# A change to a kernel

A Trainium2 kernel in raw Bass. Each change is traced through the code before it is run; then its result is given, and at the end why.

## The inputs

From the reference program:

~~~python
kernel_name = 'mk_pixart_resid_d2_seqx_r2_3b6e33'
~~~

The reference program's inputs, by name, type and shape:

~~~text
x: float32 [4, 2048, 512]
ctx_1024: float32 [4, 77, 512]
condB_tau: float32 [4]
fside_BxS2_0: float32 [4, 77]
L0_xcond_Wq: float32 [512, 512]
L0_xcond_bq: float32 [512]
L0_xcond_Wk: float32 [512, 512]
L0_xcond_bk: float32 [512]
L0_xcond_Wv: float32 [512, 512]
L0_xcond_bv: float32 [512]
L0_xcond_Wo: float32 [512, 512]
L0_xcond_bo: float32 [512]
L0_ffn_Win: float32 [512, 64]
L0_ffn_bin_: float32 [64]
L0_ffn_W1: float32 [64, 16]
L0_ffn_b1: float32 [64, 16]
L0_ffn_W2: float32 [64, 16]
L0_ffn_b2: float32 [64]
L0_ffn_Wout: float32 [64, 512]
L0_ffn_bout: float32 [512]
L1_xcond_Wq: float32 [512, 512]
L1_xcond_bq: float32 [512]
L1_xcond_Wk: float32 [512, 512]
L1_xcond_bk: float32 [512]
L1_xcond_Wv: float32 [512, 512]
L1_xcond_bv: float32 [512]
L1_xcond_Wo: float32 [512, 512]
L1_xcond_bo: float32 [512]
L1_ffn_ln_w: float32 [512]
L1_ffn_ln_b: float32 [512]
L1_ffn_Wqkv: float32 [1536, 512]
L1_ffn_Wout_l: float32 [512, 512]
L1_ffn_rt_q: float32 [1, 512]
L1_ffn_rt_kv: float32 [1, 512]
L1_ffn_gamma: float32 [512]
L1_ffn_Wq: float32 [512, 512]
L1_ffn_Wkv: float32 [1024, 512]
L1_ffn_Wout_h: float32 [512, 512]
L1_ffn_null_kv: float32 [2, 8, 64]
L1_ffn_null_q: float32 [512]
~~~

## The kernel

This version passes the check below. Parts that the changes do not touch are left out, as marked.

~~~python
import math
from collections import deque
from contextlib import ExitStack
import concourse.bass as bass
from concourse import mybir
ALU = mybir.AluOpType
ACT = mybir.ActivationFunctionType
X = mybir.AxisListType.X
F = mybir.dt.float32
I32 = mybir.dt.int32
R = mybir.dt.float32r
B, S, D = 4, 2048, 512
NK = 77
NQ, NKV = 256, 512
NT = B * S // 128
NB = NT // 4
# ... lines 17 to 26 left out
    def tick(self, ins, name, by=1):
        if name not in self.sem:
            self.sem[name] = self.stack.enter_context(self.nc.semaphore(name))
            self.val[name] = 0
        ins.then_inc(self.sem[name], by)
        self.val[name] += by
        return (name, self.val[name])
    def need(self, eng, *tokens):
        for t in tokens:
            if t is None:
                continue
            if isinstance(t, list):
                self.need(eng, *t)
                continue
            name, v = t
            key = (str(eng.engine), name)
            if self.seen.get(key, 0) < v:
                eng.wait_ge(self.sem[name], v)
                self.seen[key] = v
    def all(self):
        return list(self.val.items())
class Slots:
    def __init__(self, n):
        self.reset(range(n) if isinstance(n, int) else n)
    def reset(self, ids):
        self.ready = deque((k, []) for k in ids)
    def take(self):
        assert self.ready, "taken before it was given back"
        return self.ready.popleft()
    def give(self, k, *toks):
        self.ready.append((k, list(toks)))
class Later:
    def __init__(self):
        self.q, self.turn = (deque(), deque()), 0
    def add(self, gen, which=0):
        self.q[which].append(gen)
        return gen
# ... lines 64 to 75 left out
    def finish(self, gen):
        while gen in self.q[0] or gen in self.q[1]:
            self.one(0 if gen in self.q[0] else 1)
# ... lines 79 to 85 left out
def build(nc, a, out, parts="ABC"):
    PE, V, A, G, SY = nc.tensor, nc.vector, nc.scalar, nc.gpsimd, nc.sync
    with ExitStack() as top:
        fl = Flow(nc, top)
        tick, need = fl.tick, fl.need
        def dram(name, shape):
            return nc.dram_tensor(name, shape, F, kind="Internal").ap()
        X3d = dram("x3_scratch", (B * S, D))
        X2d = dram("x2_scratch", (B * S, D))
        Yd = dram("y_scratch", (B * S, D))
        Vd = dram("v_scratch", (2, B, 16, NK, 33))
        cumd = dram("cum_scratch", (8, S))
# ... lines 98 to 100 left out
        def load(dst, src, name, eng=SY):
            return tick(eng.dma_start(dst, src), name, 16)
        sb = alloc(top)
        ps = top.enter_context(nc.psum_tensor("ps", [128, 8, 512], F))
# ... lines 105 to 109 left out
        cols = sb("cols", [128, 16])
        scol = sb("scol", [128, 2, NT])
        mvx = sb("mvx", [128, NT, 2])
# ... lines 113 to 116 left out
        idx = sb("idx", [128, 24], I32)
        idxs = sb("idxs", [128, 24], I32)
        st = sb("st", [128, 2, 4, 6])
# ... lines 120 to 123 left out
        xn = sb("xn", [128, 3, D])
        Xn = Slots(3)
        On = sb("On", [128, 2, D])
        Ons = Slots(2)
# ... lines 128 to 158 left out
        def turn4(src, t_src, give, dst, w_dst, name, lo=None):
            kt, w = Ts.take()
            need(PE, w, t_src, t_ident)
            for c in range(4):
                m = PE.transpose(ps[:, kt, 128 * c:128 * c + 128], src[:, 128 * c:128 * c + 128], ident[:, :])
            tok = tick(m, "pe." + name)
            give(tok)
            res = ps[:, kt, :].rearrange("p (c n) -> p c n", c=4)
            if lo is None:
                need(A, tok, w_dst)
                te = tick(A.copy(dst, res), "a." + name)
            else:
                need(A, tok, w_dst)
                th = tick(A.copy(dst, res), "a.hi")
                def low():
                    need(V, th, tok, w_dst)
                    te = tick(V.tensor_tensor(lo, res, dst.bitcast(F), ALU.subtract), "v.lo")
                    Ts.give(kt, te)
                    return te
                return low
            Ts.give(kt, te)
            return te
        def mms(outp, pairs, w):
            need(PE, w)
            for i, (l, r) in enumerate(pairs):
                m = PE.matmul(outp, l, r, start=(i == 0), stop=(i == len(pairs) - 1))
            return m
        def mms3(outp, parts, w, first=True, final=True):
            need(PE, w)
            for i, (lh, ll, rh, rl) in enumerate(parts):
                PE.matmul(outp, lh, rh, start=(first and i == 0), stop=False)
                PE.matmul(outp, lh, rl, start=False, stop=False)
                m = PE.matmul(outp, ll, rh, start=False, stop=(final and i == len(parts) - 1))
            return m
        with ExitStack() as pa:
# ... lines 194 to 197 left out
            xT = [sb(f"xT{i}", [128, 2, 4, D], R) for i in (0, 1)]
            OTp = [sb(f"OTp{i}", [128, 2, 4, 128], R) for i in (0, 1)]
            bq = sb("bq", [128, 2, 4])
            bo = sb("bo", [128, D])
            cF = sb("cF", [128, D])
# ... lines 203 to 236 left out
            xslot = {}
            def load_x(L, i):
                k, w = XBs.take()
                need(SY, w, x2_tok.get(i) if L else None)
                xslot[L, i] = k
                t_x[L, i] = load(XB[:, k, :, :], X2[i] if L else xin[i], f"ld.x{k}")
# ... lines 243 to 277 left out
            def setup_kv(L):
# ... lines 279 to 292 left out
                for b in range(B):
# ... lines 294 to 303 left out
                    tok2 = tick(SY.dma_start(Vd[L, b].rearrange("h k e -> k h e"), stage[:, :, :]), "st.V", 16)
# ... lines 305 to 308 left out
            def setup_rest():
                need(V, t_small)
                tok = tick(V.scalar_tensor_tensor(fcol[:, 8:16], fcol[:, 0:8], fcol[:, 24:25], fcol[:, 8:16],
                                                  ALU.mult, ALU.add), "v.setup")
                tok = tick(V.tensor_copy(b2t[:, :], fcol[0:64, 25:26].broadcast_to([64, 128])), "v.setup")
                km, w = Ms.take()
                need(PE, tok, t_small)
                tok = tick(mms(ps[:, km, :], [(b2t[:, :], Wout[0:64, :])], w), "pe.setup")
                need(V, tok)
                tok = tick(V.tensor_tensor(cF[:, :], ps[:, km, :], cF[:, :], ALU.add), "v.setup")
# ... lines 319 to 321 left out
            t_d = tick(V.tensor_scalar(dlt[:, :, :], dlt[:, :, :], 1.0 / math.sqrt(32.0), None, ALU.mult), "v.setup")
# ... lines 323 to 330 left out
            t_f = t_cF = setup_rest()
            QTs.give(1, split_w(Wo, QT[:, 1, :, :], "o", t_wo))
            split_w(Win, zx[:, :].rearrange("p (k m) -> p k m", k=4), "in", t_win)
            KVs = Slots(2)
            kv = {}
            def load_kv(L, b):
# ... lines 337 to 342 left out
                need(SY, w, t_zero, t_V[L])
                for c, i, k0, n, r0, c0 in SEGS:
                    tv = load(VB[k][r0:r0 + n, :, c, c0:c0 + 33],
                              Vd[L, b].rearrange("(g i) k e -> i k g e", i=4)[i, k0:k0 + n], "ld.VB")
# ... lines 347 to 351 left out
            def prep(L, i, row, t_row, proj):
                bk = blks[L, i]
                xb = XB[:, bk.x, :, :]
                k, t_rs = yield from ln_stats(lambda t: xb[:, t, :], lambda t: bk.ready[t])
                yield
                kx, w = XTs.take()
                ready = []
                def ln(t):
                    kn, tn = ln_apply(k, t, xb[:, t, :], t_rs, bk.ready[t])
                    need(G, tn, t_row)
                    ready.append(tick(G.tensor_tensor(xb[:, t, :], xb[:, t, :], row, ALU.add), "g.bias"))
                    return kn, tn
                nxt = ln(0)
                yield
                for t in range(4):
                    kn, tn = nxt
                    nxt = ln(t + 1) if t < 3 else None
# ... lines 369 to 376 stand in the diff
            def qproj(L):
                def go(bk, kx, te):
                    kq, wq_ = QTs.take()
                    for c in range(4):
                        km, w = Ms.take()
                        need(PE, te, t_w["q"])
                        tok = tick(mms3(ps[:, km, :], [(Wq[0][:, k, 128 * c:128 * c + 128],
                                                        Wq[1][:, k, 128 * c:128 * c + 128],
                                                        xT[0][:, kx, k, :], xT[1][:, kx, k, :])
# ... lines 386 to 391 left out
                    bk.q = (kq, tq)
                return go
            def ffn(bk, kx, te):
                ks, w1 = STs.take()
                km, w = Ms.take()
                need(PE, te, t_w["in"])
                tok = tick(mms3(ps[:, km, :], [(Win[0][:, k, :], Win[1][:, k, :], xT[0][:, kx, k, :], xT[1][:, kx, k, :])
# ... lines 399 to 406 left out
                for j in range(9):
                    if j < 8:
                        kh, w = Hs.take()
                        need(A, w)
                        th = tick(A.activation(hh[:, kh, :], sT[:, ks, :], ACT.Relu, bias=fcol[:, 8 + j:9 + j],
                                               scale=fcol[:, j:j + 1]), "a.relu")
                        new = (kh, th)
                    if j:
                        kh, t_h = old
                        need(V, t_h)
                        if j == 1:
                            ta = tick(V.tensor_scalar(acc, hh[:, kh, :], fcol[:, 16:17], None, ALU.mult), "v.acc")
                        else:
                            need(V, ta)
                            ta = tick(V.scalar_tensor_tensor(acc, hh[:, kh, :], fcol[:, 15 + j:16 + j], acc,
                                                             ALU.mult, ALU.add), "v.acc")
# ... lines 423 to 426 left out
                STs.give(ks, th)
                yield
                for t in range(4):
                    km, w = Ms.take()
                    need(PE, ta)
                    tok = tick(mms(ps[:, km, :], [(acc[:, 128 * t:128 * t + 128], Wout[:, :])], w), "pe.wout")
                    need(V, tok, bk.ready[t])
                    x = XB[:, bk.x, t, :]
                    bk.ready[t] = tick(V.tensor_tensor(x, ps[:, km, :], x, ALU.add), "v.x")
                    Ms.give(km, bk.ready[t])
                    yield
                free["acc"] = [tok]
                need(SY, bk.ready)
                x2_tok[bk.i] = tick(SY.dma_start(X2[bk.i], XB[:, bk.x, :, :]), f"st.x2{bk.i % 2}", 16)
# ... lines 441 to 443 left out
            def scores(t, gs):
                L, bk, b = t.L, t.bk, t.b
# ... lines 446 to 451 left out
                kq = bk.q[0]
                for g in gs:
                    kp, w = Ms.take()
                    need(PE, tk)
                    t.tq = tick(mms(ps[:, kp, 0:308], [(QT[:, kq, g, 128 * t.tl:128 * t.tl + 128],
                                                         KB[kb][:, g, :])], w), "pe.S")
# ... lines 458 to 464 left out
                if t.tl == 3:
# ... lines 466 to 468 left out
                tok = tick(V.tensor_reduce(mx[:, t.s, :], sv, X, ALU.max), "v.max")
                need(G, tok)
                t.sub = tick(G.tensor_tensor(sv, sv, last(mx[:, t.s, :], NK), ALU.subtract), "g.sub")
# ... lines 472 to 487 left out
            def pv(t, hf):
                kb, tk, tv = kv[t.L, t.b]
                if hf == 0:
                    t.o, t.wo_ = Ons.take()
# ... lines 492 to 504 left out
                tr = tick(V.reciprocal(rc[:, kr, :], ov[:, :, 32]), "v.rc")
                need(V, tr)
                t.on = tick(V.tensor_tensor(On[:, t.o, 256 * hf:256 * hf + 256].rearrange("p (h d) -> p h d", h=8),
                                            ov[:, :, 0:32], last(rc[:, kr, :], 32), ALU.mult), "v.On")
                Rc.give(kr, t.on)
                Ms.give(km, t.on)
                if hf == 0:
                    return
                free["PT"] = [tok]
                if t.lastkv:
# ... lines 515 to 522 stand in the diff
                    need(PE, w, t.te, t_w["o"])
                km = t.km
                m = mms3(ps[:, km, :], [(OTp[0][:, t.ot, c, :], OTp[1][:, t.ot, c, :], Wo[0][:, c, :], Wo[1][:, c, :])
                                        for c in (2 * part, 2 * part + 1)], None, part == 0, part == 1)
                if part == 0:
                    return
                tok = tick(m, "pe.Wo")
                OTs.give(t.ot, tok)
                bk = t.bk
                x = XB[:, bk.x, t.tl, :]
                need(V, tok, bk.ready[t.tl])
                tx = tick(V.tensor_tensor(x, ps[:, km, :], x, ALU.add), "v.x")
                Ms.give(km, tx)
                if t.L == 0:
                    bk.new[t.tl] = tx
                    if t.tl == 3:
                        bk.ready = bk.new
                    return
                n = 4 * bk.i + t.tl
                need(SY, tx, x3_tok.get(n - 8))
                x3_tok[n] = tick(SY.dma_start(X3d[128 * n:128 * n + 128, :], x), f"st.x3{n % 8}", 16)
                need(V, tx, free.get("sx"))
                tok = tick(V.bn_stats(sx[:, :], x), "v.sx")
                need(V, tok)
                tok = tick(V.bn_aggr(mvx[:, n, :], sx[:, :]), "v.sx")
                need(V, tok)
                tok = tick(V.tensor_scalar(vx[:, n:n + 1], mvx[:, n, 1:2], 1e-5, None, ALU.add), "v.sx")
                free["sx"] = [tok]
                need(G, tok, t_mhalf)
                t.rx = tick(G.tensor_tensor(rsx[:, n:n + 1], vx[:, n:n + 1], mhalf[:, 0:1], ALU.pow), "g.rx")
            def route_scores(t):
                if t.L == 0:
                    return
                n = 4 * t.bk.i + t.tl
                x = XB[:, t.bk.x, t.tl, :]
                need(V, t.rx, free.get("junk"), t_rt)
                ts = tick(V.tensor_scalar(zx[:, :], x, mvx[:, n, 0:1], rsx[:, n:n + 1], ALU.subtract, ALU.mult), "v.s")
                for r in range(2):
                    need(V, ts)
                    ts = tick(V.tensor_tensor_reduce(junk[:, :], zx[:, :], rt[:, r, :], 1.0, 0.0, ALU.mult, ALU.add,
# ... lines 563 to 565 left out
                t.bk.done += [x3_tok[n], ts]
                if t.tl == 3:
                    XBs.give(t.bk.x, *t.bk.done)
            x3_tok = {}
            units = [(L, i) for L in (0, 1) for i in range(NB)]
            for L, i in units:
                bk = blks[L, i] = Blk()
                bk.i, bk.new, bk.done = i, [None] * 4, []
            seq = []
            for L, i in units:
                for tl in range(4):
                    t = Tile()
                    t.L, t.bk, t.tl, t.b = L, blks[L, i], tl, i // 4
                    t.lastkv = tl == 3 and i % 4 == 3
                    seq.append(t)
            bg = Later()
            made, fed = {}, {}
            def queue_prep(L, i):
                if i % 4 == 0:
                    bg.add(load_kv(L, i // 4))
                blks[L, i].x = xslot[L, i]
                blks[L, i].ready = [t_x[L, i]] * 4
                made[L, i] = bg.add(prep(L, i, bo[:, :], t_bo, qproj(L)))
            def free_wkv():
                XBs.give(2, f_kv["k"])
                XBs.give(3, f_kv["v"])
                load_x(0, 2)
# ... lines 593 to 597 left out
            def new_q():
                k, t = wstage.pop()
                for c in range(4):
                    t_w["q"] = split(Wq[0][:, c, :], Wq[1][:, c, :], XB[:, k, c, :], t, ("pe.Q", fl.val["pe.Q"]))
                need(SY, t_w["q"], ("g.bias", fl.val["g.bias"]))
                t_bo[:] = [load(bo[:, :], a["bo1"], "ld.bo")]
                wstage.append((k, load(XB[:, k, :, :], a["wo1"], "ld.wo")))
                yield
# ... lines 606 to 610 left out
            wstage = []
            queue_prep(0, 0)
            bg.finish(made[0, 0])
            bg.add(setup_kv(1), 1)
            made_kv = bg.add(free_wkv(), 1)
            debt = 0.0
            def pieces():
                nonlocal debt
                debt += rate / 7
                while debt >= 1:
# ... lines 621 to 658 stand in the diff
                if p2 is not None:
                    otrans(p2)
                if p1 is not None:
                    ptrans(p1, 0)
                if cur is not None:
# ... lines 664 to 671 stand in the diff
                if p1 is not None:
                    ptrans(p1, 2)
                pieces()
                if p1 is not None:
                    ptrans(p1, 3)
                if p2 is not None:
                    wo(p2, 0)
# ... lines 679 to 685 stand in the diff
                if p1 is not None:
                    pv(p1, 0)
                pieces()
                if p1 is not None:
                    pv(p1, 1)
                if cur is not None:
                    softexp(cur)
                pieces()
                pieces()
                if n == 4 * (NB + 2):
                    assert len(wstage) == 0
            bg.drain()
            done = fl.all()
        for e in (PE, V, A, G, SY):
            need(e, done)
        if "B" not in parts:
            return
        with ExitStack() as pb:
# ... lines 704 to 756 stand in the diff
            Ms.give(km, t_bv)
            km, w = Ms.take()
# ... lines 759 to 765 stand in the diff
            t_bl = tick(V.tensor_scalar(bl[:, 0:4], ps[:, km, 0:4], 0.125, None, ALU.mult), "v.setup2")
# ... lines 767 to 773 stand in the diff
            need(V, tok)
            tok = tick(V.tensor_scalar(comb[:, :], comb[:, :], 1e-5, None, ALU.add), "v.setup2")
            need(G, tok)
            tok = tick(G.tensor_tensor(comb[:, :], comb[:, :], mhalf[:, 0:1].broadcast_to([128, NT]), ALU.pow), "g.comb")
            need(V, tok)
            t_comb = tick(V.tensor_tensor(comb[:, :], comb[:, :], rsx[:, :], ALU.mult), "v.setup2")
            xu = {"read": [], "tail": None}
            vt = {}
            blocks = {}
            def prep_b(bi):
                i = bi % 4
                o = {}
# ... lines 786 to 806 stand in the diff
                kq, wq_ = QUs.take()
# ... lines 808 to 814 stand in the diff
                                           scale=0.125), "a.Q")
                    Ms.give(km, tq)
                    yield
                kk, wk_ = KUs.take()
# ... lines 819 to 825 stand in the diff
                              "a.K")
                    Ms.give(km, tk)
                    yield
                need(G, tk, wk_)
                if i == 0:
                    te1 = tick(G.memset(KU[:, kk, :, 0:64], 0.0), "g.edge")
                else:
                    pk = blocks[bi - 1]["k"]
                    tick(G.tensor_copy(KU[:, pk, :, 576:640], KU[:, kk, :, 64:128]), "g.edge")
                    te1 = tick(G.tensor_copy(KU[:, kk, :, 0:64], KU[:, pk, :, 512:576]), "g.edge")
                    blocks[bi - 1]["tk"].append(te1)
                if i == 3:
                    te1 = tick(G.memset(KU[:, kk, :, 576:640], 0.0), "g.edge")
                o["tk"] = [tk, te1]
                o["q"], o["tq"], o["k"] = kq, tq, kk
                for j in range(5 if i == 3 else 4):
                    M = 128 if j < 4 else 64
# ... lines 843 to 849 stand in the diff
                                              ps[0:M, km, :].rearrange("p (h d) -> p h d", h=8),
                                              bvl[0:M, :].rearrange("p (h d) -> p h d", h=8), ALU.add), "v.V")
                    Ms.give(km, tv)
                    vt[bi // 4, 4 * i + j] = (kv_, tv)
                    yield
                xu["read"] = [tok]
            class W:
                pass
            def scores_b(t, p):
                o = blocks[t.n // 4]
                tl = t.n % 4
                if p == 0:
                    t.s, t.ws = Sws.take()
                w_s = t.ws
                which = 1 if t.n % 16 == 0 else 2 if t.n % 16 == 15 else 0
                ks, w = SPs.take()
                need(PE, w, o["tq"], o["tk"])
                for k in range(2):
                    c = 2 * p + k
                    for h in range(2):
                        m = PE.matmul(ps[:, 2 * ks + h, 256 * k:256 * k + 256],
                                      QU[64 * h:64 * h + 64, o["q"], c, 128 * tl:128 * tl + 128],
                                      KU[64 * h:64 * h + 64, o["k"], c, 128 * tl:128 * tl + 256],
                                      start=True, stop=True)
                t.tq = tick(m, "pe.S")
                need(V, t.tq, w_s, t_wl2)
                tok = tick(V.tensor_tensor(Sw[:, t.s, 1024 * p:1024 * p + 1024].rearrange("p (j n) -> p j n", j=4),
                                           ps[:, 2 * ks:2 * ks + 2, :].rearrange("p b (k n) -> p (b k) n", k=2),
                                           mid(msk[:, which, :], 4), ALU.add), "v.Sadd")
                SPs.give(ks, tok)
                if p == 0:
                    return
                if tl == 3:
                    QUs.give(o["q"], t.tq)
                    KUs.give(o["k"], t.tq)
                sv = Sw[:, t.s, :].rearrange("p (h n) -> p h n", h=8)
                need(V, tok)
                tok = tick(V.tensor_reduce(mw[:, t.s, :], sv, X, ALU.max), "v.max")
                need(G, tok)
                t.sub = tick(G.tensor_tensor(sv, sv, last(mw[:, t.s, :], 256), ALU.subtract), "g.sub")
            def exp_b(t):
                need(A, t.sub)
                t.exp = tick(A.activation(Sw[:, t.s, :], Sw[:, t.s, :], ACT.Exp), "a.exp")
            def ptrans_b(t, q):
                kt, w = Ts.take()
                need(PE, w, t.exp)
                for c in range(4):
                    o = 512 * q + 128 * c
                    m = PE.transpose(ps[:, kt, 128 * c:128 * c + 128], Sw[:, t.s, o:o + 128], ident[:, :])
                tok = tick(m, "pe.PT")
                if q == 3:
                    Sws.give(t.s, tok)
# ... lines 902 to 904 left out
            def pv_b(t, p):
                b, j = t.n // 16, t.n % 16
                v0, v1 = vt[b, j], vt[b, j + 1]
                if p == 0:
                    t.o, t.wo_ = Ons.take()
# ... lines 910 to 912 left out
                for jj in range(4):
                    bank, k = jj % 2, jj // 2
                    pos = 4 * p + 2 * bank + k
                    for ck, v in ((0, v0), (1, v1)):
                        m = PE.matmul(ps[:, km, 65 * jj:65 * jj + 65], PU[:, 2 * pos + ck, :],
                                      VU[:, v[0], 4 * p + jj, :], start=(ck == 0), stop=(ck == 1))
# ... lines 919 to 924 left out
                t.on = tick(V.tensor_tensor(On[:, t.o, 256 * p:256 * p + 256].rearrange("p (h d) -> p h d", h=4),
                                            ov[:, :, 0:64], last(rc[:, kr, 0:4], 64), ALU.mult), "v.On")
                Rc.give(kr, t.on)
                Ms.give(km, t.on)
# ... lines 929 to 931 left out
                VUs.give(v0[0], tok)
                if j == 15:
                    VUs.give(v1[0], tok)
            def wo_b(t, part):
                if part == 0:
                    t.km, w = Ms.take()
                    need(PE, w, t.te, t_wl2)
                km = t.km
                for c in (2 * part, 2 * part + 1):
                    m = PE.matmul(ps[:, km, :], OT[:, t.ot, c, :], Wlo[:, c, :], start=(c == 0), stop=(c == 3))
                if part == 0:
# ... lines 943 to 960 stand in the diff
                need(PE, w, s_tok, t_ident)
                tok = tick(PE.transpose(ps[:, kt, 0:128], scol[:, :, :].rearrange("p r n -> p (r n)"), ident[:, :]), "pe.rt")
                need(V, tok)
                tok = tick(V.tensor_copy(sr[:, :], ps[:, kt, 0:128]), "v.rt")
                Ts.give(kt, tok)
                need(V, tok)
                tok = tick(V.tensor_reduce(rcol[:, 0:1], sr[:, :], X, ALU.max), "v.rt")
                smax, na, M, part, lnv, T, cand, dd, sel = (rcol[:, i:i + 1] for i in (1, 2, 3, 4, 5, 6, 7, 8, 9))
                logk, kcol = cols[:, 4:5], cols[:, 5:6]
# ... lines 970 to 974 left out
                tok = tick(V.tensor_reduce(er[0:1, 0:8], ps[0:1, kt, 0:128].rearrange("o (g i) -> o g i", i=16), X,
# ... lines 976 to 986 left out
                tok2 = tick(V.tensor_scalar(na, logk, -1.0, math.log(S), ALU.mult, ALU.add), "v.rt")
                need(V, tok, tok2)
                yield
                for it in range(1, ITERS):
                    tok = tick(V.tensor_tensor(M, smax, na, ALU.min), "v.rt")
                    need(V, tok)
                    tok = tick(V.tensor_scalar(zr[:, :], sr[:, :], na, M, ALU.min, ALU.subtract), "v.rt")
                    need(A, tok)
                    yield
                    te = tick(A.activation(er[:, :], zr[:, :], ACT.Exp, accum_out=part), "a.rt")
                    yield
                    km, w = Ms.take()
                    need(PE, te, w)
# ... lines 1000 to 1005 left out
                    tok = tick(V.tensor_scalar(na, lnv, M, logk, ALU.add, ALU.subtract), "v.rt")
                    need(V, tok)
                tok = tick(V.tensor_scalar(zr[:, :], sr[:, :], na, None, ALU.subtract), "v.rt")
# ... lines 1009 to 1011 left out
                tok = tick(V.tensor_tensor(zr[:, :], zr[:, :], er[:, :], ALU.subtract), "v.rt")
# ... lines 1013 to 1018 left out
                for bit in range(29, -1, -1):
# ... lines 1020 to 1022 left out
                    tok = tick(V.tensor_scalar(zr[:, :], sr[:, :], cand, 0.0, ALU.is_ge, ALU.add, accum_out=part), "v.rt")
                    tok2 = tick(V.tensor_tensor(dd, cand, T, ALU.subtract), "v.rt")
# ... lines 1025 to 1032 left out
                    tok = tick(V.scalar_tensor_tensor(T, dd, sel, T, ALU.mult, ALU.add), "v.rt")
                need(V, tok)
                tok = tick(V.tensor_scalar(zr[:, :], sr[:, :], T, 0.0, ALU.is_gt, ALU.add, accum_out=rcol[:, 10:11]), "v.rt")
                tok = tick(V.tensor_scalar(er[:, :], sr[:, :], T, 0.0, ALU.is_equal, ALU.add, accum_out=rcol[:, 11:12]),
# ... lines 1037 to 1043 left out
                tok = tick(V.tensor_scalar(rcol[:, 12:13], ps[:, km, 0:1], -1.0, kcol, ALU.mult, ALU.add), "v.rt")
                need(V, tok)
                tok = tick(V.tensor_tensor(rcol[:, 13:14], rcol[:, 12:13], ps[:, km, 1:2], ALU.subtract), "v.rt")
                Ms.give(km, tok)
                yield
                t1 = tick(V.memset(cb[:, 128:256], 1.0), "v.rt")
                need(V, t1)
                tok = tick(V.tensor_tensor_scan(cb[:, 0:128], cb[:, 128:256], er[:, :], 0.0, ALU.mult, ALU.add), "v.rt")
                need(V, tok)
                tok = tick(V.tensor_scalar(cb[:, 0:128], cb[:, 0:128], rcol[:, 13:14], None, ALU.is_le), "v.rt")
                need(V, tok)
                tok = tick(V.tensor_tensor(er[:, :], er[:, :], cb[:, 0:128], ALU.mult), "v.rt")
# ... lines 1056 to 1058 left out
                tok = tick(V.tensor_tensor_scan(cb[:, 0:128], cb[:, 128:256], er[:, :], 0.0, ALU.mult, ALU.add), "v.rt")
                t1 = tick(V.tensor_scalar(zr[:, :], sr[:, :], -1.0, 1.0, ALU.mult, ALU.add), "v.rt")
# ... lines 1061 to 1065 left out
                tok = tick(PE.matmul(ps[:, km, 0:1], tri[:, :], cb[:, 127:128], start=True, stop=True), "pe.rt")
                need(V, tok)
                tok = tick(V.tensor_scalar(er[:, :], cb[:, 0:128], ps[:, km, 0:1], None, ALU.add), "v.rt")
                Ms.give(km, tok)
                need(SY, tok, tf)
                tick(SY.dma_start(cumd.rearrange("g (i n) -> (g i) n", i=16), er[:, :]), "st.rt", 16)
                t_f = tick(SY.dma_start(fd.rearrange("(p n) o -> p (n o)", n=128), zr[:, :]), "st.rt", 16)
                need(SY, t_f, tok)
                yield
                tb = []
# ... lines 1076 to 1093 stand in the diff
                    tok = tick(V.tensor_scalar(idxf[:, c0:c1], idxf[:, c0:c1], float(B * S * r), None, ALU.add), "v.idx")
                    need(V, tok)
                    tok = tick(V.tensor_copy(idxs[:, c0:c1], idxf[:, c0:c1]), "v.idx")
# ... lines 1097 to 1103 stand in the diff
            bg.drain()
            made = {1: bg.add(prep_b(1))}
            tiles = []
            for n in range(NT):
# ... lines 1108 to 1128 stand in the diff
                    p2.te = turn4(On[:, p2.o, :], p2.on, lambda tok: Ons.give(p2.o, tok), OT[:, p2.ot, :, :], w, "OT")
# ... lines 1130 to 1135 stand in the diff
                rt_.piece()
                if p1 is not None:
                    ptrans_b(p1, 1)
                bg.piece()
                rt_.piece()
                if p1 is not None:
                    ptrans_b(p1, 2)
                if p2 is not None:
                    wo_b(p2, 0)
                if p1 is not None:
                    ptrans_b(p1, 3)
                if p2 is not None:
                    wo_b(p2, 1)
                bg.piece()
                rt_.piece()
                if p1 is not None:
                    pv_b(p1, 0)
                bg.piece()
                rt_.piece()
                if p1 is not None:
                    pv_b(p1, 1)
                if cur is not None:
                    exp_b(cur)
                bg.piece()
                rt_.piece()
            bg.drain()
            rt_.drain()
            done = fl.all()
        for e in (PE, V, A, G, SY):
# ... lines 1165 to 1167 left out
        with ExitStack() as pc:
            sb = alloc(pc)
            OT = sb("OTh", [128, 2, 4, 128])
# ... lines 1171 to 1176 left out
            XH = sb("XH", [128, 6, D])
# ... lines 1178 to 1197 left out
            Bs, XHs, PHs, PTs, Qt, O2s, SHs, OHs = (Slots(2), Slots(6), Slots(3), Slots(2), Slots(2), Slots(2), Slots(3),
                                                    Slots(2))
# ... lines 1200 to 1215 left out
            def prep_c(b):
# ... lines 1217 to 1244 left out
                t_rs = tick(G.tensor_tensor(rsh[:, :], rsh[:, :], mhalf[:, 0:6], ALU.pow), "g.rstd")
# ... lines 1246 to 1264 left out
                for j, (kx, tg) in enumerate(slots):
                    kn, w = Xn.take()
                    need(V, w, t_n, tg)
                    tn = tick(V.tensor_scalar(xn[:, kn, :], XH[:, kx, :], ss[:, k, j:j + 1], None, ALU.mult), "v.rms")
                    XHs.give(kx, tn)
                    te = turn4(xn[:, kn, :], tn, lambda tok, kn=kn: Xn.give(kn, tok),
# ... lines 1271 to 1389 left out
            def out_c(g):
                o, k = hb[g.b], hb[g.b]["k"]
                ot, w = OTs.take()
                te = turn4(On[:, g.o, :], g.on, lambda tok: Ons.give(g.o, tok), OT[:, ot, :, :], w, "OT")
# ... lines 1394 to 1399 left out
                th = tick(V.scalar_tensor_tensor(oh[:, ko, :], ps[:, km, :], fg[:, k, g.qt:g.qt + 1], yg[:, k, g.qt, :],
# ... lines 1401 to 1410 left out
            bg = Later()
            bg.add(prep_c(0))
            bg.drain()
            made = {}
# ... lines 1415 to 1452 left out
def layout(inp, np):
# ... lines 1454 to 1457 left out
    for L in (0, 1):
# ... lines 1459 to 1485 left out
    cols = np.zeros((128, 16), np.float32)
# ... lines 1487 to 1525 left out
~~~

## The check

Each version is built for the chip and then run in the instruction-level simulator with its race detector on. The run must end, and the outputs must be finite and agree with the reference within bounds. A version can fail by a data race, a semaphore race, a deadlock, NaN or inf, wrong values, a read of memory that it has not written, or a refusal by the build. The simulator fills memory that was never written with NaN and refuses most reads of bytes that still belong to an earlier tile. The race detector takes semaphore waits and drains, with what follows from them, as order. Queue order serves between TensorE's matmuls and transposes, except in the row-tile case below; on another engine it does not order a compute instruction's write after an earlier compute instruction's read, whatever the distance. It also counts as data races, when nothing orders them, two engines on one PSUM bank and 32-partition quadrant, reads included; two matmuls from different row tiles of one tiling mode into one bank and quadrant; and two Pool instructions in which different Q7 cores both read or both write the same 16 partitions, the cores being counted from each operand's start partition. A wait on an engine's compute instruction covers its earlier compute instructions. Most reads of SBUF or PSUM bytes last written under another tensor's name are refused, padding included.

## Change 1, to the kernel above

~~~diff
--- before.py
+++ after.py
@@ -369,8 +369,8 @@
                     low = turn4(xn[:, kn, :], tn, lambda tok, kn=kn: Xn.give(kn, tok),
                                 xT[0][:, kx, :, 128 * t:128 * t + 128], w, "xT",
                                 xT[1][:, kx, :, 128 * t:128 * t + 128])
-                    yield
                     te = low()
+                    yield
                 bk.ready = ready
                 yield
                 yield from proj(bk, kx, te)
@@ -515,8 +515,8 @@
                     KVs.give(kb, tok, t.tq)
             def otrans(t):
                 t.ot, w = OTs.take()
-                t.low = turn4(On[:, t.o, :], t.on, lambda tok: Ons.give(t.o, tok), OTp[0][:, t.ot, :, :], w, "OT",
-                              OTp[1][:, t.ot, :, :])
+                t.te = turn4(On[:, t.o, :], t.on, lambda tok: Ons.give(t.o, tok), OTp[0][:, t.ot, :, :], w, "OT",
+                             OTp[1][:, t.ot, :, :])()
             def wo(t, part):
                 if part == 0:
                     t.km, w = Ms.take()
@@ -621,38 +621,35 @@
                     debt -= 1
                     bg.piece()
             for n in range(len(seq) + 3):
-                rate = 9.5 if n < 4 * (NB + 1) else 4.5
+                rate = 8.5 if n < 4 * (NB + 1) else 3.5
                 cur = seq[n] if n < len(seq) else None
                 p1 = seq[n - 1] if 1 <= n <= len(seq) else None
                 p2 = seq[n - 2] if 2 <= n < len(seq) + 2 else None
                 if n >= 3:
                     route_scores(seq[n - 3])
                 if cur is not None:
+                    L, i = cur.L, cur.bk.i
                     if cur.tl == 0:
-                        L, i = cur.L, cur.bk.i
                         bg.finish(made[L, i])
-                        if (L, i) == (0, 1):
-                            bg.finish(made_kv)
-                        if (L, i - 2) in fed:
-                            bg.finish(fed[L, i - 2])
-                        if L == 1 and i < 2:
-                            bg.finish(fed[0, NB - 2 + i])
-                        if (L, i) == (0, NB - 2):
+                        if (L, i) == (0, NB - 1):
+                            bg.finish(fed[NB - 3])
+                            load_x(1, 0)
+                            bg.add(new_q())
+                        elif (L, i) == (1, 0):
+                            bg.finish(fed[NB - 2])
+                            load_x(1, 1)
+                        if n // 4 + 1 < len(units):
+                            queue_prep(*units[n // 4 + 1])
+                    elif cur.tl == 2 and L == 0 and 1 <= i <= NB - 2:
+                        bg.finish(made_kv if i == 1 else fed[i - 2])
+                        if i < NB - 2:
+                            load_x(0, i + 2)
+                        else:
                             k, w = XBs.take()
                             need(SY, w)
                             wstage.append((k, load(XB[:, k, :, :], a["wq1"], "ld.wq")))
-                        elif (L, i) == (0, NB - 1):
-                            load_x(1, 0)
-                            bg.add(new_q())
-                        elif L == 0 and i:
-                            load_x(0, i + 2)
-                        elif L == 1 and i == 0:
-                            load_x(1, 1)
-                        elif L == 1 and i + 1 < NB and i >= 1 and (1, i + 1) not in xslot:
-                            load_x(1, i + 1)
-                        nxt = units[n // 4 + 1] if n // 4 + 1 < len(units) else None
-                        if nxt:
-                            queue_prep(*nxt)
+                    elif cur.tl == 3 and L == 1 and i + 2 < NB:
+                        load_x(1, i + 2)
                     scores(cur, (0,))
                 if cur is not None:
                     scores(cur, (1,))
@@ -664,8 +661,6 @@
                     scores(cur, (2,))
                 if p1 is not None:
                     ptrans(p1, 1)
-                if p2 is not None:
-                    p2.te = p2.low()
                 if cur is not None:
                     scores(cur, (3,))
                 pieces()
@@ -679,7 +674,7 @@
                     wo(p2, 1)
                     if p2.L == 0 and p2.tl == 3:
                         i = p2.bk.i
-                        fed[0, i] = bg.add(prep(0, i, cF[:, :], t_cF, ffn), 1)
+                        fed[i] = bg.add(prep(0, i, cF[:, :], t_cF, ffn), 1)
                         if i == NB - 1:
                             new_o()
                 pieces()
@@ -704,53 +699,62 @@
             sb = alloc(pb)
             OT = sb("OT", [128, 2, 4, 128])
             Ts, Ms = Slots((4, 5)), Slots((6, 7))
-            Wl = sb("Wl", [128, 4, 3 * D])
+            Wl = [sb(f"Wl{i}", [128, 4, 3 * D], R) for i in (0, 1)]
+            xU = [sb(f"xU{i}", [128, 4, 576], R) for i in (0, 1)]
             Wlo = sb("Wlo", [128, 4, D])
             bl = sb("bl", [128, 8])
             bvl = sb("bvl", [128, D])
             msk = sb("msk", [128, 3, 256])
             nulq = sb("nulq", [128, D])
             lnwb = sb("lnwb", [128, 8])
-            XL = sb("XL", [128, 12, D])
-            xU = sb("xU", [128, 4, 576])
-            QU = sb("QU", [128, 3, 4, D])
-            KU = sb("KU", [128, 3, 4, 640])
-            VU = sb("VU", [128, 12, 8, 65])
+            XL = sb("XL", [128, 6, D])
+            XY = sb("XY", [128, 3, D])
+            QU = sb("QU", [128, 2, 4, D])
+            KU = sb("KU", [128, 2, 4, 640])
+            VU = sb("VU", [128, 11, 8, 65])
             Sw = sb("Sw", [128, 2, 2048])
             PU = sb("PU", [128, 16, 128])
             mw = sb("mw", [128, 2, 8])
             yo = sb("yo", [128, 2, D])
             route = sb("route", [128, 4, 128])
             sr, zr, er = route[:, 0, :], route[:, 1, :], route[:, 2, :]
-            junk2 = route[:, :, :].rearrange("p a b -> p (a b)").bitcast(mybir.dt.uint8)
+            Jk = route[:, :, :].rearrange("p a b -> p (a b)").bitcast(mybir.dt.uint8)[:, 0:512]
             rcol = sb("rcol", [128, 16])
             comb = sb("comb", [128, NT])
             idxf = sb("idxf", [128, 24])
-            cb = sb("cb", [128, S])
-            QUs, KUs, VUs, Sws, SPs, Yos = Slots(3), Slots(3), Slots(12), Slots(2), Slots(2), Slots(2)
+            cb = sb("cb", [128, 512])
+            idx4 = sb("idx4", [128, 24, 4])
+            QUs, KUs, VUs, Sws, SPs, Yos = Slots(2), Slots(2), Slots(11), Slots(2), Slots(2), Slots(2)
             free = {"PU": []}
-            load(Wl[:, :, :], a["wqkv"], "ld.wl")
+            raw = [t[:, :, :, :].rearrange("p s c n -> p (s c n)")[:, o:o + 3 * D] for t in (QU, KU)
+                   for o in (0, 3 * D)]
+            t_raw = [load(raw[k], a["wqkv"][:, k, :], f"ld.wl{k}", A) for k in range(4)]
+            for k in (0, 1):
+                QUs.take()
+                KUs.take()
             load(lnwb[:, :], a["lnwb"], "ld.wl")
             t_wl = load(grp[:, :], a["c_grp"], "ld.wl")
+            xt = {}
+            xy, xyfree = {}, {}
+            def load_xl(n, *w):
+                need(SY, *w)
+                xt[n] = load(XL[:, n % 6, :], X3d[128 * n:128 * n + 128, :], f"ld.xl{n % 6}")
+            def load_xy(n):
+                need(SY, xyfree.get(n - 3))
+                xy[n] = load(XY[:, n % 3, :], X3d[128 * n:128 * n + 128, :], f"ld.xy{n % 3}")
+            for n in range(6):
+                load_xl(n)
             load(Wlo[:, :, :], a["wlo"], "ld.wl2")
             load(msk[:, :, :], a["c_mask"], "ld.wl2")
             load(tri[:, :], a["c_tri"], "ld.wl2")
             t_wl2 = load(nulq[:, :], a["nulq"], "ld.wl2")
-            xt = {}
-            xlfree = {}
-            def load_xl(n):
-                k = n % 12
-                need(SY, xlfree.get(n - 12))
-                xt[n] = load(XL[:, k, :], X3d[128 * n:128 * n + 128, :], f"ld.xl{k}")
-            for n in range(8):
-                load_xl(n)
             tz = tick(V.memset(VU[:, :, :, :], 1.0), "v.setup2")
             need(V, t_wl)
             for k in range(4):
                 tl_ = tick(V.tensor_copy(Sw[:, 0, 128 * k:128 * k + 128], lnwb[:, 4 + k:5 + k].broadcast_to([128, 128])), "v.setup2")
             km, w = Ms.take()
-            need(PE, tl_, t_wl)
-            tok = tick(mms(ps[:, km, :], [(Sw[:, 0, 128 * k:128 * k + 128], Wl[:, k, 2 * D:3 * D]) for k in range(4)], w),
+            need(PE, tl_, t_wl, t_raw)
+            tok = tick(mms(ps[:, km, :], [(Sw[:, 0, 128 * k:128 * k + 128], raw[k][:, 2 * D:3 * D]) for k in range(4)], w),
                        "pe.setup2")
             need(V, tok)
             t_bv = tick(V.tensor_copy(bvl[:, :], ps[:, km, :]), "v.setup2")
@@ -759,7 +763,7 @@
             need(PE, w)
             for c in range(8):
                 for k in range(4):
-                    m = PE.matmul(ps[:, km, c:c + 1], Wl[:, k, 128 * c:128 * c + 128], lnwb[:, 4 + k:5 + k],
+                    m = PE.matmul(ps[:, km, c:c + 1], raw[k][:, 128 * c:128 * c + 128], lnwb[:, 4 + k:5 + k],
                                   start=(k == 0), stop=(k == 3))
             tok = tick(m, "pe.setup2")
             need(V, tok)
@@ -767,7 +771,14 @@
             t_bl = tick(V.tensor_copy(bl[:, 4:8], ps[:, km, 4:8]), "v.setup2")
             Ms.give(km, t_bl)
             for k in range(4):
-                t_wls = tick(V.tensor_scalar(Wl[:, k, :], Wl[:, k, :], lnwb[:, k:k + 1], None, ALU.mult), "v.setup2")
+                need(A, t_raw, t_wl)
+                th = tick(A.mul(Wl[0][:, k, :], raw[k], lnwb[:, k:k + 1]), "a.setup2")
+                need(V, t_raw, th)
+                t_wls = tick(V.scalar_tensor_tensor(Wl[1][:, k, :], raw[k], lnwb[:, k:k + 1],
+                                                    Wl[0][:, k, :].bitcast(F), ALU.mult, ALU.subtract), "v.setup2")
+            for k in (0, 1):
+                QUs.give(k, t_wls, tok)
+                KUs.give(k, t_wls, tok)
             tok = tick(V.tensor_tensor(comb[:, :], rsx[:, :], rsx[:, :], ALU.mult), "v.setup2")
             need(V, tok)
             tok = tick(V.tensor_tensor(comb[:, :], comb[:, :], mvx[:, :, 1], ALU.mult), "v.setup2")
@@ -786,21 +797,27 @@
                 blocks[bi] = o
                 need(G, xu["read"], xu["tail"])
                 if i == 0:
-                    t_tail = tick(G.memset(xU[:, :, 0:64], 0.0), "g.tail")
+                    for x in xU:
+                        t_tail = tick(G.memset(x[:, :, 0:64].bitcast(F), 0.0), "g.tail")
                 else:
-                    t_tail = tick(G.tensor_copy(xU[:, :, 0:64], xU[:, :, 512:576]), "g.tail")
+                    for x in xU:
+                        t_tail = tick(G.tensor_copy(x[:, :, 0:64], x[:, :, 512:576]), "g.tail")
                 def ln(n):
                     kn, w = Xn.take()
                     need(V, w, t_comb, xt[n])
-                    return kn, tick(V.tensor_scalar(xn[:, kn, :], XL[:, n % 12, :], mvx[:, n, 0:1], comb[:, n:n + 1],
-                                                    ALU.subtract, ALU.mult), "v.lnapply")
+                    tn = tick(V.tensor_scalar(xn[:, kn, :], XL[:, n % 6, :], mvx[:, n, 0:1], comb[:, n:n + 1],
+                                              ALU.subtract, ALU.mult), "v.lnapply")
+                    if n + 6 < NT:
+                        load_xl(n + 6, tn)
+                    return kn, tn
                 nxt = ln(4 * bi)
                 yield
                 for t in range(4):
                     kn, tn = nxt
                     nxt = ln(4 * bi + t + 1) if t < 3 else None
                     te = turn4(xn[:, kn, :], tn, lambda tok, kn=kn: Xn.give(kn, tok),
-                               xU[:, :, 64 + 128 * t:192 + 128 * t], [t_tail] + xu["read"], "xT")
+                               xU[0][:, :, 64 + 128 * t:192 + 128 * t], [t_tail] + xu["read"], "xT",
+                               xU[1][:, :, 64 + 128 * t:192 + 128 * t])()
                     yield
                 xu["tail"] = te
                 yield
@@ -808,7 +825,9 @@
                 for c in range(4):
                     km, w = Ms.take()
                     need(PE, te, t_wls)
-                    tok = tick(mms(ps[:, km, :], [(Wl[:, k, 128 * c:128 * c + 128], xU[:, k, 64:576])
+                    tok = tick(mms3(ps[:, km, :], [(Wl[0][:, k, 128 * c:128 * c + 128],
+                                                    Wl[1][:, k, 128 * c:128 * c + 128],
+                                                    xU[0][:, k, 64:576], xU[1][:, k, 64:576])
                                                    for k in range(4)], w), "pe.Q")
                     need(A, tok, wq_, t_bl)
                     tq = tick(A.activation(QU[:, kq, c, :], ps[:, km, :], ACT.Identity, bias=bl[:, c:c + 1],
@@ -819,7 +838,9 @@
                 for c in range(4):
                     km, w = Ms.take()
                     need(PE, w)
-                    tok = tick(mms(ps[:, km, :], [(Wl[:, k, D + 128 * c:D + 128 * c + 128], xU[:, k, 64:576])
+                    tok = tick(mms3(ps[:, km, :], [(Wl[0][:, k, D + 128 * c:D + 128 * c + 128],
+                                                    Wl[1][:, k, D + 128 * c:D + 128 * c + 128],
+                                                    xU[0][:, k, 64:576], xU[1][:, k, 64:576])
                                                    for k in range(4)], w), "pe.K")
                     need(A, tok, wk_)
                     tk = tick(A.activation(KU[:, kk, c, 64:576], ps[:, km, :], ACT.Identity, bias=bl[:, 4 + c:5 + c]),
@@ -843,7 +864,8 @@
                     kv_, wv_ = VUs.take()
                     km, w = Ms.take()
                     need(PE, te, t_tail)
-                    tok = tick(mms(ps[0:M, km, :], [(xU[:, k, 128 * j:128 * j + M], Wl[:, k, 2 * D:3 * D])
+                    tok = tick(mms3(ps[0:M, km, :], [(xU[0][:, k, 128 * j:128 * j + M], xU[1][:, k, 128 * j:128 * j + M],
+                                                      Wl[0][:, k, 2 * D:3 * D], Wl[1][:, k, 2 * D:3 * D])
                                                      for k in range(4)], w), "pe.V")
                     need(V, tok, wv_, t_bv, tz)
                     tv = tick(V.tensor_tensor(VU[0:M, kv_, :, 0:64],
@@ -943,18 +965,18 @@
                     return
                 tok = tick(m, "pe.Wo")
                 OTs.give(t.ot, tok)
-                x = XL[:, t.n % 12, :]
-                need(V, tok)
+                x = XY[:, t.n % 3, :]
+                need(V, tok, xy[t.n])
                 ty = tick(V.tensor_tensor(x, ps[:, km, :], x, ALU.add), "v.y")
                 Ms.give(km, ty)
                 need(SY, ty)
-                t_st = tick(SY.dma_start(Yd[128 * t.n:128 * t.n + 128, :], x), f"st.y{t.n % 12}", 16)
+                t_st = tick(SY.dma_start(Yd[128 * t.n:128 * t.n + 128, :], x), f"st.y{t.n % 3}", 16)
                 ko, w = Yos.take()
                 need(G, ty, w, t_wl2)
                 to = tick(G.tensor_tensor(yo[:, ko, :], x, nulq[:, :], ALU.add), "g.yo")
                 need(SY, to)
                 Yos.give(ko, tick(SY.dma_start(out[128 * t.n:128 * t.n + 128, :], yo[:, ko, :]), f"st.o{ko}", 16))
-                xlfree[t.n] = [t_st, to]
+                xyfree[t.n] = [t_st, to]
             idx_tok = {}
             def routing():
                 kt, w = Ts.take()
@@ -1076,18 +1098,24 @@
                 for g in range(8):
                     r, b = g // 4, g % 4
                     need(SY, tb)
-                    tl_ = load(cb[:, :], cumd[g:g + 1, :].broadcast_to([128, S]), "ld.cb")
-                    yield
-                    for j in range((2, 4)[r]):
-                        c = (2 * b + j) if r == 0 else (8 + 4 * b + j)
-                        need(V, tl_)
-                        tok = tick(V.tensor_scalar(Jk, cb[:, :], cols[:, j:j + 1], 0.0, ALU.is_le, ALU.add,
-                                                   accum_out=idxf[:, c:c + 1]), "v.idx")
+                    for q in range(4):
+                        need(SY, tb)
+                        tl_ = load(cb[:, :], cumd[g:g + 1, 512 * q:512 * q + 512].broadcast_to([128, 512]), "ld.cb")
+                        yield
+                        yield
+                        for j in range((2, 4)[r]):
+                            c = (2 * b + j) if r == 0 else (8 + 4 * b + j)
+                            need(V, tl_)
+                            tok = tick(V.tensor_scalar(Jk, cb[:, :], cols[:, j:j + 1], 0.0, ALU.is_le, ALU.add,
+                                                       accum_out=idx4[:, c, q:q + 1]), "v.idx")
+                            need(V, tok)
+                            if j % 2:
+                                yield
                         tb = [tok]
-                        need(V, tok)
-                        yield
                     c0 = 2 * b if r == 0 else 8 + 4 * b
                     c1 = c0 + (2, 4)[r]
+                    tok = tick(V.tensor_reduce(idxf[:, c0:c1], idx4[:, c0:c1, :], X, ALU.add), "v.idx")
+                    need(V, tok)
                     tok = tick(V.tensor_scalar(idxf[:, c0:c1], idxf[:, c0:c1], float(S * b), None, ALU.add), "v.idx")
                     need(V, tok)
                     tick(V.tensor_copy(idx[:, c0:c1], idxf[:, c0:c1]), "v.idx")
@@ -1097,7 +1125,6 @@
                     tb.append(tok)
                     idx_tok[0] = tok
                     yield
-            Jk = junk2
             bg, rt_ = Later(), Later()
             rt_.add(routing())
             bg.add(prep_b(0))
@@ -1108,21 +1135,14 @@
                 t = W()
                 t.n = n
                 tiles.append(t)
-            for n in range(8, 9):
-                load_xl(n)
             for n in range(NT + 2):
                 cur = tiles[n] if n < NT else None
                 p1 = tiles[n - 1] if 1 <= n <= NT else None
                 p2 = tiles[n - 2] if n >= 2 else None
                 if cur is not None:
-                    if n % 4 == 2:
-                        bi = (n + 2) // 4
-                        if bi < NB:
-                            bg.finish(made[bi])
-                        if bi + 1 < NB:
-                            made[bi + 1] = bg.add(prep_b(bi + 1))
-                    if n + 9 < NT:
-                        load_xl(n + 9)
+                    if n % 4 == 3 and n // 4 + 1 < NB:
+                        bg.finish(made[n // 4 + 1])
+                    load_xy(n)
                     scores_b(cur, 0)
                 if p2 is not None:
                     p2.ot, w = OTs.take()
@@ -1130,6 +1150,8 @@
                 rt_.piece()
                 if cur is not None:
                     scores_b(cur, 1)
+                    if n % 4 == 3 and n // 4 + 2 < NB:
+                        made[n // 4 + 2] = bg.add(prep_b(n // 4 + 2))
                 if p1 is not None:
                     ptrans_b(p1, 0)
                 bg.piece()
~~~

### Trace

1. Hunks in order.
 - `prep`: `te = low()` moves before the `yield`.
 - `otrans`: calls the low half at once into `t.te`; `p2.low()` goes.
 - Main loop of A: rates fall; `load_x`, `wq1` staging and the `finish` calls move to other tiles; `fed` is keyed by `i`.
 - B allocations: `Wl` and `xU` become float32r hi/lo pairs; `XL` 6, new `XY` 3, `QU`/`KU` 2, `VU` 11, `cb` 512 wide, new `idx4`, `Jk` 512 bytes.
 - B setup: raw weights staged in `QU`/`KU`, then split.
 - `prep_b`: split transposes, `mms3`, two tail copies, `load_xl` inside `ln`.
 - `wo_b`: residual taken from `XY`.
 - Routing: `cumd` counted in four quarters.
 - B loop: `prep_b` is queued at n%4==3.

2. Immediate low half. `turn4` takes `kt`; A waits `tok, w_dst`, V waits `th, tok, w_dst`, then `Ts.give(kt, te)`. PE's next user of the bank waits the V token, and V had waited `th`, so A's read is covered too. `wo` waits `t.te`, which covers both halves of `OTp`. `Ts` is now held for less time.

3. XB slots in A. Slots 0 to 3 are inferred from `XBs.give(2..)`, `give(3..)`. `free_wkv` gives 2 and 3, and x2 takes one. At i=1, tl=2 (n=6) x3 takes the other. At i=2, n=10, `finish(fed[0])`: `fed[0]` was made at n=5, when p2=seq[3]. Loads for i=1..13 cover x3..x15. At i=14, n=58, `fed[12]` (made n=53) is finished; 13, 14, 15 are live and wq1 takes the fourth. At n=60 `fed[13]` (made n=57) is finished before `load_x(1,0)`; at n=64 `fed[14]` (made n=61) before `load_x(1,1)`. Each take has a give, if the ffn's left-out tail gives its slot.

4. Layer 1. At n=67 `load_x(1,2)` needs a slot: x(1,0), x(1,1), x(0,15) and the wo1 stage hold four. `new_o()` runs at n=65 and the assert on `wstage` supports its emptying the stage; its lines are left out. At n=71, x(1,0) was given by `route_scores(seq[67])` at n=70. Each later load follows the same way. `queue_prep(1,2)` at n=68 finds the slot set at n=67.

5. Does `queue_prep(0,2)` at n=4 find `xslot[0,2]`? The old line `bg.finish(made_kv)` ran at n=4; now it runs at n=6. The slot is set by `free_wkv`, behind `setup_kv(1)` on queue 1. Iterations 0 to 3 pass roughly 4·8.5·6/7 = 29 pieces with six calls each, shared with `prep(0,1)`, whose printed yields are of the order of a dozen. The yields of `setup_kv` and the rule of `piece` are left out, so this closes only as likely; a miss would be a KeyError at build.

6. B space. Changed tensors before, per partition: 24576+24576+9216+24576+30720+24960+8192 = 146816 bytes. After: `Wl` 49152, `xU` 18432, `XL` 12288, `XY` 6144, `QU` 16384, `KU` 20480, `VU` 22880, `cb` 2048, `idx4` 384: 148192. Growth is 1376. The other printed B tensors: `OT` 4096, `Wlo` 8192, `bvl` 2048, `msk` 3072, `nulq` 2048, `Sw` 16384, `PU` 8192, `yo` 4096, `route` 2048, small ones 544: 50720. B is 198912. Top-level tensors with printed sizes add 11712: `xn` 6144, `On` 4096, `mvx` and `scol` 512 each, and 448 in `cols`, `idx`, `idxs`, `st`. That makes 210624 against about 208 KiB, the usable size the Trainium skill's SBUF page gives. About 2,200 bytes remain for the unseen ones, among them `ident`, `grp`, `tri`, `rsx`, `mhalf`. Three 512-byte squares plus one 256-byte row make 1792. Tight, not shown to overflow.

7. Raw staging. `QU` has 4096 floats, `KU` 5120; slices 0:1536 and 1536:3072 fit. Loads go to names `ld.wl0..3`, after every engine waited `done`. PE waits `t_raw`; A waits `t_raw, t_wl`; V waits `t_raw, th`. Slots return with `t_wls, tok`; `tok` is still the second `pe.setup2`, since no line between reassigns it. V's last instruction waited A's last `th`. The first `QU` and `KU` writes wait `wq_` and `wk_`. `A.mul` with a [128,1] operand matches the per-partition scale that the ScalarE page describes.

8. `xU`. G waits `xu["read"]` and `xu["tail"]`, and copies columns 512:576 of both halves; A and V wait `t_tail`, the later of the two Pool instructions. All operands start at partition 0, so no Q7 cores cross. PE waits `te, t_wls`, then `t_tail`. The `mms3` tuples give Wh·xh + Wh·xl + Wl·xh for Q and K, and the same products with the sides exchanged for V. The fp32 memset into float32r bytes writes 0.0, the same bits in either dtype; whether the builder objects is not stated.

9. `XL`. `ln(n)` waits `xt[n]`, then SY waits `tn` before loading n+6 into slot n%6. Prep 0 applies 0..3 and loads 6..9; prep 1 uses 4..7; the last load is 63. Each semaphore's earlier value was waited by V before the next load, so counts do not mix.

10. `XY`. At iteration n `load_xy(n)` waits `xyfree[n-3]`, set by `wo_b` of tile n-3 in iteration n-1; it holds the store and the Pool read. V waits `xy[t.n]` before the add. n=3 waits tile 0, and n=63 waits tile 60.

11. `QU`/`KU` with two slots. Blocks 0 and 1 hold both. At n=3 `finish(made[1])` precedes the scores, so the right edge of block 0 is in its `tk`; `scores_b(cur,1)` gives block 0's slots, and only then is `prep_b(2)` added. The Pool read of `KU[pk,512:576]` precedes `te1`, which PE waits before the `t.tq` used in the give. Last: n=59 finishes block 15.

12. `VU` with 11. At n=4k+3 `pv_b` of tiles through 4k+1 has given its slots. Ordinary: 8-2+4 = 10. With the five-tile block in any of the three places: 9-2+4 = 11 or 8-2+5 = 11. Exactly enough, without counting later frees.

13. Routing. `Jk` is bytes 0:512 of `route`, which is `sr`. Its last readers lie before the `er`/`zr` stores that SY waits before `ld.cb`, and V waits that load. Each quarter's reload waits `tb`, its last reader. `idx4` columns c0..c1, all q, are written and waited before `tensor_reduce`; the four counts sum to the full count. `cb`'s scans use columns 0:256 only.

14. Weighing. No certain fault was found. The possible ones are build-time: the missing `xslot[0,2]`, SBUF space, and the builder's view of float32r writes. The riskiest new access is the reuse of staged `QU`/`KU`, closed by `QUs.give(k, t_wls, tok)` and its partner. The forecast is a pass.

Verdict before the run: it passes the check (chance of passing: 77 in 100).

### Result

The version failed with a semaphore race.

~~~text
SemaphoreRace: PE (I-21108) waits for semaphore $168 ld.wl2 >= 16, which can be met by Activation (I-21083) (incremented it to 16) and also by SP (I-21096) (incremented it to 80): on hardware the wait may pass after either.
~~~

## Trying a fix

The message says that PE (I-21108) waits for `ld.wl2` >= 16, which the Activation load (I-21083) can meet, and SP (I-21096) too. The changed line names the raw loads `f"ld.wl{k}"`, so `raw[2]` ticks `ld.wl2` to 16. That name already belongs to SP's loads of `Wlo`, `msk`, `tri` and `nulq`, which carry it to 16 + 4·16 = 80. `need(PE, tl_, t_wl, t_raw)` asks for 16. SP's increments are ordered neither after that wait nor after Activation's load, so they could release PE before `raw[2]` has landed. Step 7 listed the names and missed this. The `t_raw` waits of A and V are exposed likewise. The repair needs a separate semaphore: a new prefix serves all waiters without ordering SP's loads behind the raw ones. No other new printed load or store name collides.

~~~diff
--- before.py
+++ after.py
@@ -729,5 +729,5 @@
             raw = [t[:, :, :, :].rearrange("p s c n -> p (s c n)")[:, o:o + 3 * D] for t in (QU, KU)
                    for o in (0, 3 * D)]
-            t_raw = [load(raw[k], a["wqkv"][:, k, :], f"ld.wl{k}", A) for k in range(4)]
+            t_raw = [load(raw[k], a["wqkv"][:, k, :], f"ld.wraw{k}", A) for k in range(4)]
             for k in (0, 1):
                 QUs.take()
~~~

Each raw load now has a semaphore that one transfer alone raises, so 16 means its data landed. `t_wl2` becomes 64, met only by SP's four loads. One semaphore more is needed, while `XL` and the stores of `Yd` use fewer than before. The build went through, which eases the trace's doubts about `xslot` and space. What remains is a later fault hidden behind this one, in `prep_b`, `XY` or the quartered routing; the recount found none. Chance of passing: 82 in 100.

The patched version passed the check.

The run confirms that the shared name was the fault and that nothing hidden behind it fails this check; the patched version was not run on a chip. The patch cures the fault: each raw load has its own semaphore, and `t_wl2` counts only SP's four loads. It gives up neither an overlap nor a part of the change. The try says that the repair needs a separate semaphore, which is stricter than the rule: making SP wait for the raw loads before it issues its four loads on `ld.wl2` would order their increments too, but it would give up that overlap. The reordering in the first phase and the `VU` count passed only together with the rest.

## Why change 1 failed

The deciding rule is settled for waits on at least a count that only DMAs raise: an increment that the wait did not count is safe only when it is ordered after the wait or after the increments that the wait counted.

Before the change, the weights came in through `load(Wl[:, :, :], a["wqkv"], "ld.wl")` on the same queue as `lnwb` and `grp`. `t_wl` stood at the total of all three loads, so no uncounted increment could meet it.

A chip is exposed too: the Trainium skill's DMA page says that DMAs in flight on one semaphore can satisfy a wait before the data has landed, with stale reads observed. PE, ScalarE or VectorE could then take bytes of `raw[2]` that have not landed (not run).

The trace in hindsight. Step 7 went wrong: it took "PE waits `t_raw`" as proof of arrival without asking whether its four names were new. Expanding the format and comparing it with the printed `load(Wlo[:, :, :], a["wlo"], "ld.wl2")` would have shown the clash, since `if name not in self.sem` makes equal strings share one semaphore.

Step 9 did ask whether counts of one semaphore mix, but only for the `XL` loads. Step 14's "No certain fault was found" falls with step 7, and so does its view that `QUs.give(k, t_wls, tok)` and its partner close the reuse: for `KU` slot 0, which holds `raw[2]`, `t_wls` descends from the ambiguous wait. The recounted byte totals of step 6 hold. The doubts listed in step 14 (`xslot[0,2]`, space, float32r writes) did not stop the patched version, which passes with those lines unchanged.

To carry over. When a change adds loads under a formatted semaphore name, expand every value of the format and compare it with every other name in the code, those ticked later included. A match makes an early count ambiguous when its increment is ordered neither after the wait nor after the increments that the wait counted; being issued later on the same DMA queue does not give that order.
